# A change to a kernel

A Trainium2 kernel in raw Bass. Each change is traced through the code before it is run; then its result is given, and at the end why.

## The inputs

The reference program's inputs, by name, type and shape:

~~~text
x: float32 [2, 1024, 256]
cond_2048: float32 [2, 512]
itok_S_0_1023: int32 [1024]
cond_1024: float32 [2, 256]
mask_BxSx1_fk1: float32 [2, 1024, 1]
mask_BxS_ff1: float32 [2, 1024]
L0_cond_ln_w: float32 [256]
L0_cond_ln_b: float32 [256]
L0_cond_Wq: float32 [256, 256]
L0_cond_bq: float32 [256]
L0_cond_Wk: float32 [256, 256]
L0_cond_bk: float32 [256]
L0_cond_Wv: float32 [256, 256]
L0_cond_bv: float32 [256]
L0_cond_W_emb: float32 [512, 512]
L0_cond_b_emb: float32 [512]
L0_cond_ln2_w: float32 [256]
L0_cond_ln2_b: float32 [256]
L0_cond_W_out: float32 [256, 256]
L0_cond_b_out: float32 [256]
L1_cond_W_ada: float32 [512, 768]
L1_cond_b_ada: float32 [768]
L1_cond_gamma: float32 [256]
L1_cond_beta: float32 [256]
L1_cond_W_in: float32 [256, 1024]
L1_cond_conv_w: float32 [512, 1, 4]
L1_cond_conv_b: float32 [512]
L1_cond_W_xp: float32 [512, 96]
L1_cond_W_dt: float32 [64, 512]
L1_cond_b_dt: float32 [512]
L1_cond_A_log: float32 [512, 16]
L1_cond_D_param: float32 [512]
L1_cond_W_out: float32 [512, 256]
L2_cond_norm1_g: float32 [256]
L2_cond_norm1_b: float32 [256]
L2_cond_norm2_g: float32 [256]
L2_cond_norm2_b: float32 [256]
L2_cond_Wx: float32 [512, 256]
L2_cond_bx: float32 [512]
L2_cond_Wz: float32 [512, 256]
L2_cond_bz: float32 [512]
L2_cond_Wf: float32 [256, 512]
L2_cond_bf: float32 [256]
L2_cond_Wada: float32 [768, 512]
L2_cond_bada: float32 [768]
L2_cond_Wc1: float32 [512, 512]
L2_cond_bc1: float32 [512]
L2_cond_Wc2: float32 [512, 512]
L2_cond_bc2: float32 [512]
L2_cond_Wdbc1: float32 [96, 512]
L2_cond_Wdt1: float32 [512, 64]
L2_cond_bdt1: float32 [512]
L2_cond_Alog1: float32 [512, 16]
L2_cond_Dp1: float32 [512]
L2_cond_Wdbc2: float32 [96, 512]
L2_cond_Wdt2: float32 [512, 64]
L2_cond_bdt2: float32 [512]
L2_cond_Alog2: float32 [512, 16]
L2_cond_Dp2: float32 [512]
L3_cond_norm_w: float32 [256]
L3_cond_norm_b: float32 [256]
L3_cond_q_w: float32 [256, 256]
L3_cond_q_b: float32 [256]
L3_cond_k_w: float32 [256, 256]
L3_cond_k_b: float32 [256]
L3_cond_v_w: float32 [256, 256]
L3_cond_v_b: float32 [256]
L3_cond_emb_w: float32 [512, 512]
L3_cond_emb_b: float32 [512]
L3_cond_sb_norm_w: float32 [256]
L3_cond_sb_norm_b: float32 [256]
L3_cond_out_w: float32 [256, 256]
L3_cond_out_b: float32 [256]
~~~

## The kernel

This version passes the check below. Parts that the changes do not touch are left out, as marked.

~~~python
import concourse.bass as bass
from concourse import mybir
from contextlib import ExitStack
F32 = mybir.dt.float32
BF16 = mybir.dt.bfloat16
I32 = mybir.dt.int32
U32 = mybir.dt.uint32
ALU = mybir.AluOpType
ACT = mybir.ActivationFunctionType
AX = mybir.AxisListType
NB, S, D, E = 2, 1024, 256, 512
NT = NB * S // 128
TB = S // 128
NS, NR = 16, 64
# ... lines 15 to 19 left out
    def up(self, key=None):
        self.n += self.step
        if key is not None:
            self.value[key] = self.n
        return self.sem, self.step
    def at(self, key):
        return self.sem, self.value.get(key, 0) if Sig.counting else self.value[key]
    def now(self):
        return self.sem, self.n
# ... lines 29 to 32 left out
    def wait_ge(self, sem, value):
        if value > self.had.get(sem, 0):
            self.had[sem] = value
            self.eng.wait_ge(sem, value)
# ... lines 37 to 41 left out
class Banks:
    place, given = {}, {}
    def __init__(self, first=0, n=8, width=1):
        self.first, self.n, self.width, self.at, self.held = first, n, width, 0, [[] for _ in range(n)]
    def restart(self):
        self.at, self.held = 0, [[] for _ in range(self.n)]
    def follow(self, other, slots):
        self.at, self.held = 0, [[key for i in some for key in other.held[i]] for some in slots]
    def seek(self, i):
        self.at = i
# ... lines 52 to 57 left out
    def give(self, key, *marks):
        self.given[key] = list(marks)
# ... lines 60 to 73 left out
def program(nc, T, out):
    with ExitStack() as ctx:
# ... lines 76 to 113 left out
        spread, scaled, formed = sig("b_diagonal"), sig("scaled_by_b"), sig("u_formed")
# ... lines 115 to 138 left out
        def col(name, j=0, n=1):
            o = COLS[name][0] + j
            return COL[:, o:o + n]
# ... lines 142 to 144 left out
        banks = Banks()
        def bank(key):
            return PS[:, banks.place.get(key, 0), :]
# ... lines 148 to 150 left out
        def norm_v(e, w, tag, src, dst, tiles, wait):
# ... lines 152 to 158 left out
            for i in tiles:
                e.tensor_scalar(dst(i), src(i), MV[:, i, 0:1], RS[:, i:i + 1], ALU.subtract, ALU.mult).then_inc(*dve.up((tag, i)))
        def moments_v(e, w, tag, tiles):
# ... lines 162 to 166 left out
            e.tensor_scalar(VE[:, a:b], MV[:, a:b, 1], EPS, None, ALU.add).then_inc(*dve.up((tag, "var")))
# ... lines 168 to 183 left out
        def turn_s(e, w, tag, dst, chunks, func, scale, bias):
            for c in chunks:
                for h in range(2):
                    w.wait_ge(*pe.at((tag, c, h)))
                    e.activation(dst(h, c), bank((tag, c, h)), func, scale=scale(h, c // 2), bias=bias(h, c // 2)).then_inc(*act.up((tag, c, h)))
# ... lines 189 to 194 left out
        def tokens_t(e, w, key, lhs, nk, wt, bias, tiles, ring=banks):
# ... lines 196 to 215 left out
        def column_mods_v(e, w, layer, bias, wn, bn):
# ... lines 217 to 219 left out
            for m, at in orders(layer):
                e.tensor_scalar(MT[:, m, :], o[:, 2 * m:2 * m + 2], col(bias, at // 128), None, ALU.add).then_inc(*dve.up())
            banks.give(("mods", layer), dve.now())
            w.wait_ge(*dve.now())
            e.tensor_scalar(MT[:, 0:2, :], MT[:, 0:2, :], 1.0, None, ALU.add).then_inc(*dve.up())
            w.wait_ge(*dve.now())
            for h in range(2):
                e.tensor_scalar(GH[:, layer, 0, h, :], MT[:, h, :], col(wn, h), None, ALU.mult).then_inc(*dve.up())
                e.scalar_tensor_tensor(out=GH[:, layer, 1, h, :], in0=MT[:, h, :], scalar=col(bn, h), in1=MT[:, 2 + h, :],
                                       op0=ALU.mult, op1=ALU.add).then_inc(*dve.up(("gh", layer)))
# ... lines 230 to 246 left out
        def row_sum_v(e, w, n):
# ... lines 248 to 250 left out
            e.tensor_tensor(o[:, a:b], bank(("rows", n))[0:2, 0:b - a], WR[:, a:b], ALU.add).then_inc(*dve.up())
            banks.give(("rows", n), dve.now())
        def row_mods_v(e, w):
# ... lines 254 to 256 left out
            for g in range(2):
                e.scalar_tensor_tensor(out=MW[:, 256 * (g + 1):256 * (g + 2)], in0=WR[:, 512:768], scalar=1.0, in1=WR[:, 1024 + 256 * g:1280 + 256 * g],
                                       op0=ALU.add, op1=ALU.mult).then_inc(*dve.up())
            w.wait_ge(*dve.now())
            e.tensor_tensor(MW[:, 512:768], MW[:, 512:768], WR[:, 256:512], ALU.add).then_inc(*dve.up("row_mods"))
        def modulations_v(e, w):
# ... lines 263 to 265 left out
            e.tensor_scalar(negA[:, :, :], negA[:, :, :], -1.0, None, ALU.mult).then_inc(*dve.up("neg_a"))
# ... lines 267 to 286 left out
        def first_sp(e, w):
# ... lines 288 to 311 left out
            e.dma_start(W2[:, 3968:7040], T["wzc"][:, 0:3072]).then_inc(*transfer("wzc0").up(0))
# ... lines 313 to 317 left out
        def first_p(e, w):
# ... lines 319 to 330 left out
            for i in range(0, NT, 4):
                e.tensor_tensor(X[:, i:i + 4, :], X[:, i:i + 4, :], BO.unsqueeze(1).broadcast_to([128, 4, D]), ALU.add).then_inc(*pool.up("x_bias"))
# ... lines 333 to 402 left out
        def first_s(e, w):
            w.wait_ge(*transfer("cols").at(0))
            e.activation(sc[:, :, :], col("c", 0, 8).rearrange("p (k b) -> p k b", k=4), ACT.Silu).then_inc(*act.up("silu_c"))
            turn_s(e, w, "xn", lambda h, c: XN[:, h, c * 512:(c + 1) * 512], range(4), ACT.Identity, lambda h, b: col("l0w", h), lambda h, b: col("l0b", h))
            for b in range(NB):
                for h in range(2):
                    j, kt = 2 * h + b, KT[:, h, b * S:(b + 1) * S]
                    w.wait_ge(*dve.at(("kmax", b, h)))
                    e.activation(kt, kt, ACT.Exp, bias=kmax[:, j:j + 1], accum_out=ksum[:, j:j + 1]).then_inc(*act.up(("kexp", b, h)))
            for i in range(0, NT, 2):
                for j in (i, i + 1):
                    w.wait_ge(*pe.at(("qv", j)))
                    e.activation(V0[:, j, :], bank(("qv", j))[:, 256:512], ACT.Copy, scale=col("mask", j)).then_inc(*act.up(("v", j)))
                w.wait_ge(*dve.at(("qsub", i + 1)))
                q3 = Q0[:, i:i + 2, :].rearrange("p i (g e) -> p (i g) e", e=32)
                e.activation(q3, q3, ACT.Exp).then_inc(*act.up(("qexp", i)))
# ... lines 419 to 421 left out
            for c in range(4):
                for h in range(2):
                    w.wait_ge(*pe.at(("qt", c, h)))
                    e.activation(QT[:, h, c * 512:(c + 1) * 512], bank(("qt", c, h)), ACT.Copy).then_inc(*act.up(("qt", c, h)))
# ... lines 426 to 430 left out
            for n, name in enumerate(("l1A", "l2A1", "l2A2")):
                e.activation(negA[:, n, :], col(name, 0, 64), ACT.Exp).then_inc(*act.up("exp_a"))
# ... lines 433 to 435 left out
        def first_v(e, w):
# ... lines 437 to 444 left out
            e.tensor_scalar(MB, MB, 1.0, BIG, ALU.subtract, ALU.mult).then_inc(*dve.up())
            w.wait_ge(*dve.now())
            w.wait_ge(*transfer("cols").at(0))
            for b in range(NB):
                for h in range(2):
                    for c in (2 * b, 2 * b + 1):
                        w.wait_ge(*pe.at(("k", b, h, c)))
                        e.scalar_tensor_tensor(out=KT[:, h, c * 512:(c + 1) * 512], in0=bank(("k", b, h, c)), scalar=col("l0bk", h),
                                               in1=MB[:, b, (c % 2) * 512:(c % 2 + 1) * 512], op0=ALU.add, op1=ALU.add).then_inc(*dve.up())
# ... lines 454 to 459 left out
            for i in range(0, NT + 2, 2):
                for j in (i, i + 1) if i < NT else ():
# ... lines 462 to 470 left out
                    e.tensor_tensor(q3, b3, m.unsqueeze(2).broadcast_to([128, 8, 32]), ALU.add).then_inc(*dve.up(("qsub", j)))
# ... lines 472 to 479 left out
                e.tensor_reduce(qsum, q3, AX.X, ALU.add).then_inc(*dve.up())
# ... lines 481 to 483 left out
                e.tensor_tensor(q3, q3, qsum.unsqueeze(2).broadcast_to([128, 16, 32]), ALU.mult).then_inc(*dve.up(("qn", i)))
            column_mods_v(e, w, 0, "l0be", "l0w2", "l0b2")
            for b in range(NB):
                for h in range(2):
                    j = 2 * h + b
                    w.wait_ge(*pe.at(("att", b, h)))
                    e.scalar_tensor_tensor(out=ATT[:, j, :], in0=bank(("att", b, h))[:, 0:128], scalar=ksum[:, j:j + 1], in1=bmask[:, :],
                                           op0=ALU.mult, op1=ALU.mult).then_inc(*dve.up(("att", b, h)))
# ... lines 492 to 498 left out
            for b in range(NB):
                for i in range(b * TB, b * TB + TB, 2):
                    w.wait_ge(*pe.at(("o0", i)))
                    e.tensor_tensor(X[:, i:i + 2, :], X[:, i:i + 2, :], pair(("o0", i)), ALU.add).then_inc(*dve.up())
# ... lines 503 to 510 left out
                for i in tiles:
                    e.tensor_scalar(XG[b][:, i % TB, :], X[:, i, :], MV[:, i, 0:1], RS[:, i:i + 1], ALU.subtract, ALU.mult).then_inc(*dve.up((("ln1", b), i)))
        WK = 26640
        DUD = area(29712, 2, 4, 512)
        diag = W2[:, 8064:8576].rearrange("p (m n) -> p m n", m=4)
        spare = small[:, 200:201]
        Bt = small[:, 8:136].rearrange("p (i s) -> p i s", s=NS)
        CAR = small[:, 136:200]
        XD, XD2 = area(WK, S), area(WK + S, S)
# ... lines 520 to 524 left out
        class Run:
            def __init__(self, q, U, DT, DUT, n, rev, more, wxp, wdt, bdt, dcol):
                self.q, self.U, self.DT, self.DUT, self.n, self.rev = q, U, DT, DUT, n, rev
                self.wxp, self.wdt, self.bdt, self.dcol = wxp, wdt, bdt, dcol
                self.H = [more[1][:, 0:1024].rearrange("p (a b) -> p a b", a=2)] + [area(WK + 3072 + 1024 * j, 2, 512) for j in range(4)]
                self.G = [more[0][:, 512 * j:512 * (j + 1)] for j in range(4)] + [more[1][:, 1024:1536], more[1][:, 1536:2048]]
                self.order = (1, 0) if rev else (0, 1)
                self.steps = [(ci, s) for ci in self.order for s in range(NS)]
# ... lines 533 to 541 left out
                     (area(10240, 2048), area(12288, 2048)) if n else (w2all if b else area(0, 2048), area(4096, 2048)),
                     Wdbc[n], Wdt[n], ("l2bdt1", "l2bdt2")[n], ("l2D1", "l2D2")[n]) for b in range(NB) for n in range(2)]
        def project_xd_t(e, w, r, c, ready):
# ... lines 545 to 551 stand in the diff
        def turn_du_t(e, w, r, p, j):
            o = take(w, ("dut", r.q, p, j))
            w.wait_ge(*dve.at(("du", r.q, p)))
            for m in range(4):
                t = e.transpose(o[:, m * 128:(m + 1) * 128], DUD[:, p, m, j * 128:(j + 1) * 128], ident[:, :])
            t.then_inc(*pe.up(("dut", r.q, p, j)))
        def inputs_t(e, w, r, ready, more, begun=False):
            q = r.q
            if not begun:
                banks.seek(4)
                project_xd_t(e, w, r, r.order[0], ready)
            more(0)
            banks.seek(5)
# ... lines 565 to 571 stand in the diff
                for j in range(4):
# ... lines 573 to 620 stand in the diff
            w.wait_ge(*pe.at(("dut", r.q, 0, j)))
            e.activation(g, bank(("dut", r.q, 0, j)), ACT.Copy, scale=b).then_inc(*scaled.up((r.q, 0, j)))
        def copy_du_s(e, w, r, p, j):
# ... lines 624 to 636 stand in the diff
            return (dve if first_state(r, j)[2] else act).at(("dut", r.q, 0, j))
# ... lines 638 to 665 stand in the diff
        def second_half(w, r):
# ... lines 667 to 673 stand in the diff
            w.wait_ge(*transfer(f"c_store{q}").at(0))
            w.wait_ge(*dve.at(("du", q, 0)))
            for k in range(32):
                ci, s = r.steps[k]
                if k >= 2:
                    w.wait_ge(*weighed.at((q, 2 * (k - 2) + 1)))
                e.dma_start(CB[k % 2], scrc[q][s:s + 1, ci * 512:(ci + 1) * 512].partition_broadcast(128)).then_inc(*transfer(f"c_load{k % 2}").up((q, k)))
# ... lines 681 to 684 left out
        def take_s(e, w, r, p, j, y):
            w.wait_ge(*added.at((r.q, PAIRS_N // 2 * (p + 1) - 1)))
            e.activation(y(4 * r.order[p] + j), PS[:, j, :], ACT.Copy).then_inc(*act.up(("took", r.q, p, j)))
        def take_v(e, w, r, p, j, y):
            o = y(4 * r.order[p] + j)
            w.wait_ge(*added.at((r.q, PAIRS_N // 2 * (p + 1) - 1)))
            if r.n == 2:
# ... lines 692 to 698 stand in the diff
                k, dt = divmod(i, 4)
                if k < 32:
                    ci = r.steps[k][0]
                    if ci == r.order[1]:
                        second_half(w, r)
# ... lines 704 to 710 stand in the diff
                        for j in range(4):
                            t = e.matmul(o[:, j * 128:(j + 1) * 128], r.DUT[:, 4 * ci + j, dt * 128:(dt + 1) * 128], DB[k // 2 % 2][:, j, :],
# ... lines 713 to 719 stand in the diff
            def open_y(ci, j):
                if (ci, j) in opened:
                    return False
                opened.add((ci, j))
                if ci == r.order[0]:
                    w.wait_ge(*(dve if j < 2 else act).at(("dut", q, 1, j)))
# ... lines 726 to 728 left out
            def add_up(pair):
                ci = r.steps[pair // 2][0]
                w.wait_ge(*weighed.at((q, pair)))
                for dt in (pair % 2 * 2, pair % 2 * 2 + 1):
                    for j in range(4):
                        t = e.matmul(PS[:, j, dt * 128:(dt + 1) * 128], r.H[pair % HS][:, dt % 2, j * 128:(j + 1) * 128], ident[:, :],
                                     start=open_y(ci, j), stop=True, is_transpose=True, skip_group_check=True)
                t.then_inc(*added.up((q, pair)))
            def add_skip(ci, n):
                dt, j = divmod(n, 4)
                w.wait_ge(*dve.at(("diag", q)))
                e.matmul(PS[:, j, dt * 128:(dt + 1) * 128], r.U[:, dt, ci * 512 + j * 128:ci * 512 + (j + 1) * 128], diag[:, dt, :],
                         start=open_y(ci, j), stop=True, skip_group_check=True)
            for i in range(3):
                form_u(i)
            for i in range(UNITS):
                k, dt = divmod(i, 4)
                ci, s = r.steps[k]
# ... lines 747 to 754 stand in the diff
            for pair in range(PAIRS_N - 3, PAIRS_N):
                if pair == PAIRS_N - 1 and back:
                    back(0)
                add_up(pair)
                if pair == PAIRS_N - 3 and early:
                    early()
            if back:
                back(1)
        def run_s(e, w, r, y, more, early=None):
            q = r.q
            def scale_b(k, j):
                if k < 32:
                    ci, s = r.steps[k]
                    if 2 * k + j >= 6:
                        w.wait_ge(*formed.at((q, 4 * ((2 * k + j - 6) // 4 * 2) + 3)))
                    if ci == r.order[1]:
                        second_half(w, r)
                    e.activation(r.G[(2 * k + j) % 6], r.DUT[:, 4 * ci + j, :], ACT.Copy, scale=Bt[:, 4 * ci + j, s:s + 1]).then_inc(*scaled.up((q, k, j)))
            def spread_b(k, j):
                if k < 32:
                    ci, s = r.steps[k]
                    if k >= 4:
                        w.wait_ge(*formed.at((q, 4 * (k - 4) + 3)))
                    e.activation(DB[k // 2 % 2][:, j, :], ident[:, :], ACT.Copy, scale=Bt[:, 4 * ci + j, s:s + 1]).then_inc(*spread.up((q, k, j)))
            def keep(pair):
                k, h = divmod(pair, 2)
                ci, s = r.steps[k]
                if ci == r.order[0]:
                    w.wait_ge(*scanned.at((q, 2 * pair + 1)))
                    e.activation(CAR[:, 4 * s + 2 * h:4 * s + 2 * h + 2], r.H[pair % HS][:, :, 0 if r.rev else 511], ACT.Copy).then_inc(*carried.up((q, pair)))
            def decay(i):
                k, dt = divmod(i, 4)
# ... lines 787 to 793 stand in the diff
            w.wait_ge(*dve.at("neg_a"))
# ... lines 795 to 808 stand in the diff
                k, dt = divmod(i, 4)
                if i == TAKEN_AT + 1:
                    for j in range(4):
# ... lines 812 to 823 left out
            if early:
                early()
            for j in range(4):
# ... lines 827 to 833 stand in the diff
                    if not by_scalar(r, p, j):
                        take_v(e, w, r, p, j, y)
            for i in range(UNITS):
                k, dt = divmod(i, 4)
# ... lines 838 to 843 stand in the diff
                    w.wait_ge(*pe.at(("dut", q, 1, 3)))
                w.wait_ge(*decayed.at((q, i)))
                w.wait_ge(*formed.at((q, i)))
                if i >= 2 * HS:
                    w.wait_ge(*added.at((q, i // 2 - HS)))
                init = 0.0
                if ci == r.order[1]:
                    w.wait_ge(*carried.at((q, 2 * s + dt // 2)))
                    init = CAR[:, 4 * s + dt:4 * s + dt + 1]
                h, a, u = (v[:, ::-1] if r.rev else v for v in (r.H[i // 2 % HS][:, dt % 2, :], A_B[i % 4], PS[:, 4 + i % 4, :]))
                e.tensor_tensor_scan(h, a, u, init, ALU.mult, ALU.add).then_inc(*scanned.up((q, i)))
            if back:
                back(0)
            take_y(1)
            if back:
                back(1)
            for j in range(4):
                banks.give(("last y", q, j), took(r, 1, j))
                banks.give(("last u", q, j), scanned.at((q, UNITS - 4 + j)))
        def run_p(e, w, r):
            q = r.q
            for pair in range(PAIRS_N):
# ... lines 866 to 871 left out
                e.tensor_tensor(h, h, CB[k % 2].unsqueeze(1).broadcast_to([128, 2, 512]), ALU.mult).then_inc(*weighed.up((q, pair)))
        def turn_back_t(e, w, r, p, y):
            c = r.order[p]
            for m in range(4):
                o = take(w, ("back", r.q, p, m))
                for j in range(4):
                    w.wait_ge(*took(r, p, j))
                    t = e.transpose(o[:, j * 128:(j + 1) * 128], y(4 * c + j)[:, m * 128:(m + 1) * 128], ident[:, :])
                t.then_inc(*pe.up(("back", r.q, p, m)))
        def turn_back_v(e, w, r, p, dst, gates):
            o = slice(r.order[p] * 512, (r.order[p] + 1) * 512)
            for m in range(4):
                w.wait_ge(*pe.at(("back", r.q, p, m)))
                e.tensor_tensor(dst[:, m, o], bank(("back", r.q, p, m)), gates[:, m, o], ALU.mult).then_inc(*dve.up(("back", r.q, p, m)))
                banks.give(("back", r.q, p, m), dve.now())
        Wzs = W2[:, 3968:4992].rearrange("p (k n) -> p k n", k=4)
# ... lines 888 to 907 stand in the diff
        def fuse_v(e, w, n):
            w.wait_ge(*pe.at(("bzc", n)))
            b4 = bank(("bzc", n))[:, 0:8].rearrange("p (j e) -> p j e", e=2)
            e.tensor_tensor(Bzc[:, 4 * n:4 * n + 4], b4[:, :, 0], col(("l2bc1", "l2bc2")[n], 0, 4), ALU.add).then_inc(*dve.up(("bzc", n)))
            banks.give(("bzc", n), dve.now())
# ... lines 913 to 915 left out
        def moments2_v(e, w, b):
            w.wait_ge(*dve.now())
            stats_v(e, ("ln2a", b), lambda i: X[:, b * TB + i, :], range(TB))
# ... lines 919 to 925 stand in the diff
                e.tensor_scalar(SK[:, i, :], X[:, b * TB + i, :], MV[:, i, 0:1], RS[:, i:i + 1], ALU.subtract, ALU.mult).then_inc(*dve.up())
            w.wait_ge(*dve.now())
            e.tensor_tensor(SK, SK, G2[:, b:b + 1, :].broadcast_to([128, TB, D]), ALU.mult).then_inc(*dve.up())
            w.wait_ge(*dve.now())
            e.tensor_tensor(SK, SK, H2[:, b:b + 1, :].broadcast_to([128, TB, D]), ALU.add).then_inc(*dve.up())
# ... lines 931 to 937 left out
        ZT = area(0, 4, S)
        Y1 = [area(4096, 4, E), area(8192, 4, E)]
        YD1 = area(10240, 4, S)
# ... lines 941 to 943 left out
        def y1(i):
            return Y1[i // 4][:, i % 4, :]
        def layer1_sp(e, w):
            store_c_sp(e, w, runs[0])
            w.wait_ge(*act.at(("wzc", 0)))
            w.wait_ge(*dve.at(("bzc", 0)))
            e.dma_start(w2all, T["wzc"][:, 3072:5120]).then_inc(*transfer("wzc1").up(0))
# ... lines 951 to 954 left out
            w.wait_ge(*pe.at(("bt", 1, 1)))
# ... lines 956 to 972 left out
        def layer1_t(e, w):
            for b in range(NB):
                r = runs[b]
                w.wait_ge(*transfer(f"gather1_{b}").at(0))
                banks.seek(0)
# ... lines 978 to 980 left out
                    for c in range(2):
                        w.wait_ge(*act.at(("ht", 2 * b + c, 1)))
                        project_t(e, w, ("xm", b, m, c), lambda k, m: W_in[:, k, m * 128:(m + 1) * 128], 2, m, lambda k: HT[:, k, c * 512:(c + 1) * 512])
# ... lines 984 to 991 stand in the diff
        def layer1_s(e, w):
            for b in range(NB):
                r = runs[b]
# ... lines 995 to 1000 left out
                for m in range(4):
                    for c in range(2):
                        w.wait_ge(*pe.at(("xm", b, m, c)))
                        e.activation(XM[:, m, 3 + c * 512:3 + (c + 1) * 512], bank(("xm", b, m, c)), ACT.Copy).then_inc(*act.up(("xm", b, m, c)))
                        banks.give(("xm", b, m, c), act.now())
                for m, gates in enumerate(((), (0, 1), (2,), (3, 4, 5, 6, 7))):
                    w.wait_ge(*dve.at(("conv", b, m)))
                    e.activation(r.U[:, m, :], ACC[:, m, :], ACT.Silu, bias=col("l1cb", m)).then_inc(*act.up(("u", b, m)))
                    for i in gates:
                        n, c = divmod(i, 2)
                        w.wait_ge(*pe.at(("z", b, n, c)))
# ... lines 1012 to 1019 stand in the diff
                if b:
                    w.wait_ge(*pe.at(("yg", 0, 6)))
                e.memset(XM[:, :, 0:3], 0.0).then_inc(*dve.up())
                w.wait_ge(*dve.now())
                for m in range(4):
                    w.wait_ge(*act.at(("xm", b, m, 1)))
                    e.tensor_scalar(ACC[:, m, :], XM[:, m, 0:S], col("l1cw", 4 * m), None, ALU.mult).then_inc(*dve.up())
                    for j in range(1, 4):
                        w.wait_ge(*dve.now())
                        e.scalar_tensor_tensor(out=ACC[:, m, :], in0=XM[:, m, j:j + S], scalar=col("l1cw", 4 * m + j), in1=ACC[:, m, :],
                                               op0=ALU.mult, op1=ALU.add).then_inc(*dve.up(("conv", b, m)))
                def add_first():
# ... lines 1032 to 1040 stand in the diff
                for j in range(0, TB, 2):
                    w.wait_ge(*pe.at(("yg", b, j)))
                    e.tensor_tensor(YG(b)[:, j:j + 2, :], pair(("yg", b, j)), gate1[:, b:b + 1, :].broadcast_to([128, 2, D]), ALU.mult).then_inc(*dve.up(("yg", b, j)))
                    banks.give(("yg", b, j), dve.now())
        def fill_ones(e, v):
            e.activation(v, ones[96:102, 0:1].broadcast_to([6, v.shape[1]]), ACT.Copy, scale=1.0 + 16256 / 2 ** 23).then_inc(*act.up("ones"))
        XH3 = [area(16384, TB, D), area(32768, TB, D)]
        Wx = w2(1792, 2, 512)
        Wf = w2(2816, 4, 256)
        MX = area(2048, 4, S)
# ... lines 1051 to 1064 stand in the diff
            w.wait_ge(*act.at(("wzc", n)))
            for m, c in jobs:
                w.wait_ge(*act.at((("xs", b), c, 1)))
                project_t(e, w, ("z2", b, n, m, c), lambda k, m: Wzc[n][:, k, m * 128:(m + 1) * 128], 2, m, lambda k: XS[:, k, c * 512:(c + 1) * 512])
        def z_s(e, w, b, n, jobs):
            w.wait_ge(*dve.at(("bzc", n)))
            for m, c in jobs:
                w.wait_ge(*pe.at(("z2", b, n, m, c)))
                e.activation(Z2[n][:, m, c * 512:(c + 1) * 512], bank(("z2", b, n, m, c)), ACT.Identity,
                             bias=Bzc[:, 4 * n + m:4 * n + m + 1]).then_inc(*act.up(("z2", b, n, c)))
                banks.give(("z2", b, n, m, c), act.now())
        def gates_t(e, w, b, jobs):
            for m, c in jobs:
# ... lines 1078 to 1084 stand in the diff
            w.wait_ge(*act.at(("mx", b)))
            for p, c in enumerate(runs[3 + 2 * b].order):
                g = MX[:, :, c * 512:(c + 1) * 512]
                e.activation(g, g, ACT.Silu).then_inc(*act.up(("gate", b, p)))
        def layer2_sp(e, w):
            w.wait_ge(*pe.at(("yg", 1, 6)))
            e.dma_start(W2[:, 2816:3840], T["w2"][:, 2816:3840]).then_inc(*transfer("wf").up(0))
            for q in range(2, 6):
# ... lines 1093 to 1095 left out
                if q == 5:
                    w.wait_ge(*pe.at(("mx", 1, 1, 1)))
                    e.dma_start(W2[:, 0:2048], T["w3"]).then_inc(*transfer("w3").up(0))
                run_sp(e, w, runs[q])
        def layer2_t(e, w):
            for b in range(NB):
                one, two = runs[2 + 2 * b], runs[3 + 2 * b]
# ... lines 1103 to 1106 left out
                def begin_two():
                    project_xd_t(e, w, two, two.order[0], second_z)
                turn_t(e, w, ("xs", b), lambda i, h: LN2[b][:, i, h * 128:(h + 1) * 128], (0, 1), lambda i: w.wait_ge(*dve.at((("ln2b", b), i))))
# ... lines 1110 to 1118 stand in the diff
                    tokens_t(e, w, ("o2", b, j), lambda k, i: YD2[:, k, i * 128:(i + 1) * 128], 4, lambda k: Wf[:, k, :], "l2bf", (j, j + 1))
        def layer2_s(e, w):
            for b in range(NB):
                one, two = runs[2 + 2 * b], runs[3 + 2 * b]
                def begin_two():
                    w.wait_ge(*scanned.at((one.q, UNITS - 1)))
                    copy_xd_s(e, w, two, two.order[0])
                turn_s(e, w, ("xs", b), lambda h, c: XS[:, h, c * 512:(c + 1) * 512], (0, 1), ACT.Identity,
                       lambda h, _: col("l2g2", h), lambda h, _: col("l2b2", h))
                z_s(e, w, b, 0, z_jobs(0)[0:6])
                inputs_s(e, w, one, lambda part: z_s(e, w, b, 1, z_jobs(1)[PARTS[part]]) if part else z_s(e, w, b, 0, z_jobs(0)[6:8]))
                w.wait_ge(*dve.at("x1"))
                run_s(e, w, one, y2, lambda part: z_s(e, w, b, 1, z_jobs(1)[PARTS[part]]), begin_two)
                w.wait_ge(*taken.at((2 + 2 * b, 1, 1)))
                w.wait_ge(*added.at((2 + 2 * b, PAIRS_N - 1)))
                inputs_s(e, w, two, lambda part: gates_s(e, w, b, GATES[PARTS[part]]), True)
                run_s(e, w, two, y2, lambda part: gates_s(e, w, b, GATES[PARTS[part]]))
                open_gates_s(e, w, b)
                if b:
                    w.wait_ge(*pe.at(("back", 5, 1, 3)))
                    fill_ones(e, W2[96:102, 7440:8464])
                    fill_ones(e, A[96:102, 24576:32768])
        def layer2_v(e, w):
            for b in range(NB):
                SK = skip_tiles(b)
                def add_second():
                    w.wait_ge(*transfer("gather2_1").at(0))
                    e.tensor_tensor(X[:, TB:NT, :], X[:, TB:NT, :], YR[1], ALU.add).then_inc(*dve.up("x1"))
# ... lines 1147 to 1157 left out
                for j in (4, 6, 0, 2):
                    v, x = SK[:, j:j + 2, :], X[:, b * TB + j:b * TB + j + 2, :]
                    w.wait_ge(*pe.at(("o2", b, j)))
                    e.tensor_tensor(v, v, pair(("o2", b, j)), ALU.add).then_inc(*dve.up())
                    banks.give(("o2", b, j), dve.now())
                    w.wait_ge(*dve.now())
                    e.tensor_tensor(v, v, gate2[:, b:b + 1, :].broadcast_to([128, 2, D]), ALU.mult).then_inc(*dve.up())
                    w.wait_ge(*dve.now())
                    e.tensor_tensor(x, x, v, ALU.add).then_inc(*dve.up(("x2", b)))
# ... lines 1167 to 1234 left out
        def front_s(e, w, job):
            if isinstance(job, int):
                w.wait_ge(*pool.at("v_ones"))
                w.wait_ge(*pe.at(("v3", job)))
                e.activation(v4[:, job, :, 0:16], bank(("v3", job))[:, 0:256].rearrange("p (h e) -> p h e", e=16), ACT.Copy,
                             scale=col("maskf", job)).then_inc(*act.up(("v3", job)))
                banks.give(("v3", job), act.now())
            elif job[4]:
# ... lines 1243 to 1245 left out
                e.activation(QK[n][:, h, (2 * b + c) * 512:(2 * b + c + 1) * 512], bank(key), ACT.Identity,
                             bias=col(("l3bq", "l3bk")[n], h)).then_inc(*act.up(key))
# ... lines 1248 to 1298 left out
        def max_rows_v(e, w, k):
            w.wait_ge(*dve.at(("part", k)))
# ... lines 1301 to 1329 left out
        def ahead_v(e, w, i, halves=(0, 1)):
            if 0 in halves and rows_due(i) is not None:
                max_rows_v(e, w, rows_due(i))
            if i < len(items):
                k, nt = items[i]
                for c in halves:
                    q = c * TB + nt
                    w.wait_ge(*pe.at(("trial", k, nt, c)))
                    if k >= 2:
                        w.wait_ge(*dve.at(("part", k - 2)))
                    e.tensor_reduce(NM[:, k % 2, q:q + 1], bank(("trial", k, nt, c)), AX.X, ALU.max, negate=True).then_inc(*dve.up(("trial", k, nt, c)))
                    banks.give(("trial", k, nt, c), dve.now())
                if nt == TB - 1 and c == 1:
                    w.wait_ge(*dve.now())
                    e.tensor_tensor(MN[:, k % 2, 0:TB], NM[:, k % 2, 0:TB], NM[:, k % 2, TB:2 * TB], ALU.min).then_inc(*dve.up(("part", k)))
# ... lines 1345 to 1389 left out
        def normalise_v(e, w, u):
            b, g = units[u]
            y = Yt[:, b * TB:(b + 1) * TB, HQ * 16 * g:HQ * 16 * (g + 1)].rearrange("p q (j e) -> p q j e", j=HQ)
            for c in range(2):
# ... lines 1394 to 1400 left out
                e.tensor_tensor(y[:, 4 * c:4 * c + 4], f4[:, :, :, 0:16], r.unsqueeze(3).broadcast_to([128, 4, HQ, 16]), ALU.mult).then_inc(*dve.up(("y3", u)))
# ... lines 1402 to 1415 left out
        def tail_v(e, w, b, n):
            if n == 0:
# ... lines 1418 to 1421 left out
                for half in LAST:
                    w.wait_ge(*pool.at((("lny3", half[0]), "rsqrt")))
                    for i in half:
                        e.tensor_scalar(Yt[:, i, :], Yt[:, i, :], MV[:, i, 0:1], RS[:, i:i + 1], ALU.subtract, ALU.mult).then_inc(*dve.up(("lny3", b, i)))
            if n >= 2:
# ... lines 1427 to 1429 left out
                e.tensor_tensor(X[:, i:i + 2, :], X[:, i:i + 2, :], pair(("o3", i)), ALU.add).then_inc(*dve.up(("x3", i)))
# ... lines 1431 to 1461 left out
        def layer3_p(e, w):
# ... lines 1463 to 1475 left out
            for i in range(0, NT, 4):
                e.tensor_tensor(X[:, i:i + 4, :], X[:, i:i + 4, :], BO3.unsqueeze(1).broadcast_to([128, 4, D]), ALU.add).then_inc(*pool.up("x3_bias"))
            for u, mt, last in steps():
                for j in range(HQ):
                    ahead_p(e, w, LEAD + 32 * u + 4 * mt + j)
                if u == 4 and mt == 7:
                    tail_p(e, w, 0, 0)
                    w.wait_ge(*pool.at((("lny3", 0), "rsqrt")))
                    for i in range(TB):
                        e.tensor_scalar(Yt[:, i, :], Yt[:, i, :], MV[:, i, 0:1], RS[:, i:i + 1], ALU.subtract, ALU.mult).then_inc(*pool.up(("lny3", 0, i)))
# ... lines 1486 to 1625 left out
        def _(e):
            tensor(e, Waits(e))
        @block.scalar
        def _(e):
            scalar(e, Waits(e))
        @block.vector
        def _(e):
            vector(e, Waits(e))
        @block.gpsimd
        def _(e):
            gpsimd(e, Waits(e))
        @block.sync
        def _(e):
# ... lines 1639 to 1696 left out
~~~

## The check

Each version is built for the chip and then run in the instruction-level simulator with its race detector on. The run must end, and the outputs must be finite and agree with the reference within bounds. A version can fail by a data race, a semaphore race, a deadlock, NaN or inf, wrong values, a read of memory that it has not written, or a refusal by the build. The simulator fills memory that was never written with NaN and refuses most reads of bytes that still belong to an earlier tile. The race detector takes semaphore waits and drains, with what follows from them, as order. Queue order serves between TensorE's matmuls and transposes, except in the row-tile case below; on another engine it does not order a compute instruction's write after an earlier compute instruction's read, whatever the distance. It also counts as data races, when nothing orders them, two engines on one PSUM bank and 32-partition quadrant, reads included; two matmuls from different row tiles of one tiling mode into one bank and quadrant; and two Pool instructions in which different Q7 cores both read or both write the same 16 partitions, the cores being counted from each operand's start partition. A wait on an engine's compute instruction covers its earlier compute instructions. Most reads of SBUF or PSUM bytes last written under another tensor's name are refused, padding included.

## Change 1, to the kernel above

~~~diff
--- before.py
+++ after.py
@@ -545,7 +545,7 @@
             ready(c)
             project_t(e, w, ("xd", r.q, c), lambda k, m: r.wxp[:, k, :], 4, 0, lambda k: r.U[:, k, c * 512:(c + 1) * 512], M=96)
         def project_dt_t(e, w, r, c):
-            w.wait_ge(*act.at(("xd_twin", r.q, c)))
+            w.wait_ge(*(act if c == r.order[0] else dve).at(("xd_twin", r.q, c)))
             for m in range(4):
                 o, h, x = take(w, ("dt", r.q, m, c)), slice(m % 2 * 64, m % 2 * 64 + 64), XD2 if m % 2 else XD
                 e.matmul(o, r.wdt[h, m * 128:(m + 1) * 128], x[h, c * 512:(c + 1) * 512], start=True, stop=True).then_inc(*pe.up(("dt", r.q, m, c)))
@@ -565,7 +565,7 @@
             project_dt_t(e, w, r, r.order[0])
             project_xd_t(e, w, r, r.order[1], ready)
             more(1)
-            banks.seek(3)
+            banks.seek(4)
             project_dt_t(e, w, r, r.order[1])
             for c in r.order:
                 o = take(w, ("bt", q, c))
@@ -573,48 +573,49 @@
                     t = e.transpose(o[:, j * 128:j * 128 + 96], XD[0:96, (4 * c + j) * 128:(4 * c + j + 1) * 128], ident[0:96, 0:96])
                 t.then_inc(*pe.up(("bt", q, c)))
             more(2)
-            banks.seek(4)
+            banks.seek(0)
             for j in range(4):
                 turn_du_t(e, w, r, 0, j)
-            more(3)
-            banks.seek(0)
         def copy_xd_s(e, w, r, c):
             w.wait_ge(*pe.at(("xd", r.q, c)))
             e.activation(XD[0:96, c * 512:(c + 1) * 512], bank(("xd", r.q, c))[0:96, :], ACT.Copy).then_inc(*act.up(("xd", r.q, c)))
             e.activation(XD2[64:128, c * 512:(c + 1) * 512], bank(("xd", r.q, c))[0:64, :], ACT.Copy).then_inc(*act.up(("xd_twin", r.q, c)))
             banks.give(("xd", r.q, c), act.now())
+        def decline_s(e, w, r, p, d):
+            g = DUD[:, p, 2 * d:2 * d + 2, :]
+            w.wait_ge(*act.at(("abs", r.q, 2 * d + 1, r.order[p])))
+            e.activation(g, g, ACT.Exp, scale=-1.0).then_inc(*act.up(("exp", r.q, p, d)))
+        def log_s(e, w, r, p, d):
+            g = DUD[:, p, 2 * d:2 * d + 2, :]
+            w.wait_ge(*act.at(("exp", r.q, p, d)))
+            e.activation(g, g, ACT.Ln, bias=1.0).then_inc(*act.up(("ln", r.q, p, d)))
         def inputs_s(e, w, r, more, begun=False):
             q = r.q
-            def size(p):
-                for m in range(4):
+            def size(p, d):
+                for m in range(2 * d, 2 * d + 2):
                     w.wait_ge(*pe.at(("dt", q, m, r.order[p])))
                     e.activation(DUD[:, p, m, :], bank(("dt", q, m, r.order[p])), ACT.Abs, bias=col(r.bdt, m)).then_inc(*act.up(("abs", q, m, r.order[p])))
-            def decline(p):
-                w.wait_ge(*act.at(("abs", q, 3, r.order[p])))
-                e.activation(DUD[:, p, :, :], DUD[:, p, :, :], ACT.Exp, scale=-1.0).then_inc(*act.up(("exp", q, p)))
-            def log(p):
-                w.wait_ge(*act.at(("exp", q, p)))
-                e.activation(DUD[:, p, :, :], DUD[:, p, :, :], ACT.Ln, bias=1.0).then_inc(*act.up(("ln", q, p)))
             if not begun:
                 copy_xd_s(e, w, r, r.order[0])
             more(0)
             if not begun:
                 e.preload_act_table_set("natural_log_exp_and_others")
-            size(0)
-            decline(0)
-            copy_xd_s(e, w, r, r.order[1])
-            log(0)
+            size(0, 0)
+            decline_s(e, w, r, 0, 0)
+            size(0, 1)
+            log_s(e, w, r, 0, 0)
+            decline_s(e, w, r, 0, 1)
+            log_s(e, w, r, 0, 1)
             more(1)
-            size(1)
+            size(1, 0)
+            size(1, 1)
             for c in r.order:
                 w.wait_ge(*pe.at(("bt", q, c)))
                 e.activation(Bt[:, 4 * c:4 * c + 4, :], bank(("bt", q, c)).rearrange("p (j e) -> p j e", j=4)[:, :, 64:80], ACT.Copy).then_inc(*act.up(("bt", q, c)))
                 banks.give(("bt", q, c), act.now())
-            decline(1)
-            log(1)
             more(2)
         def first_state(r, j):
-            return r.G[j], Bt[:, 4 * r.order[0] + j, 0:1], r.q >= 2 and j >= 2
+            return r.G[j], Bt[:, 4 * r.order[0] + j, 0:1], j < 2
         def scale_du_s(e, w, r, j):
             g, b, _ = first_state(r, j)
             w.wait_ge(*act.at(("bt", r.q, r.order[0])))
@@ -624,13 +625,15 @@
             w.wait_ge(*pe.at(("dut", r.q, p, j)))
             e.activation(r.DUT[:, 4 * r.order[p] + j, :], bank(("dut", r.q, p, j)), ACT.Copy).then_inc(*act.up(("dut", r.q, p, j)))
             banks.give(("dut", r.q, p, j), act.now())
-        def scale_du_v(e, w, r, j):
-            g, b, _ = first_state(r, j)
-            w.wait_ge(*act.at(("bt", r.q, r.order[0])))
-            w.wait_ge(*pe.at(("dut", r.q, 0, j)))
-            e.tensor_scalar(g, bank(("dut", r.q, 0, j)), b, None, ALU.mult).then_inc(*dve.up(("scaled", r.q, j)))
+        def copy_xd_v(e, w, r, c):
+            w.wait_ge(*pe.at(("xd", r.q, c)))
+            e.tensor_copy(XD[0:96, c * 512:(c + 1) * 512], bank(("xd", r.q, c))[0:96, :]).then_inc(*dve.up(("xd", r.q, c)))
+            e.tensor_copy(XD2[64:128, c * 512:(c + 1) * 512], bank(("xd", r.q, c))[0:64, :]).then_inc(*dve.up(("xd_twin", r.q, c)))
+            banks.give(("xd", r.q, c), dve.now())
         def copy_du_v(e, w, r, p, j):
             w.wait_ge(*pe.at(("dut", r.q, p, j)))
+            if p == 0:
+                w.wait_ge(*scaled.at((r.q, 0, j)))
             e.tensor_copy(r.DUT[:, 4 * r.order[p] + j, :], bank(("dut", r.q, p, j))).then_inc(*dve.up(("dut", r.q, p, j)))
             banks.give(("dut", r.q, p, j), dve.now())
         def first_copied(r, j):
@@ -638,28 +641,31 @@
         def first_half(w, r):
             for j in range(4):
                 w.wait_ge(*first_copied(r, j))
-        def inputs_v(e, w, r, meanwhile=None, late=None):
+        def relu_v(e, w, r, p):
+            c = r.order[p]
+            for m in range(4):
+                w.wait_ge(*act.at(("abs", r.q, m, c)))
+                e.tensor_scalar(r.DT[:, m, c * 512:(c + 1) * 512], bank(("dt", r.q, m, c)), col(r.bdt, m), 0.0, ALU.add, ALU.max).then_inc(*dve.up(("relu", r.q, m, c)))
+                banks.give(("dt", r.q, m, c), dve.now())
+        def delta_v(e, w, r, p, d):
+            c = r.order[p]
+            g, t, u = DUD[:, p, 2 * d:2 * d + 2, :], r.DT[:, 2 * d:2 * d + 2, c * 512:(c + 1) * 512], r.U[:, 2 * d:2 * d + 2, c * 512:(c + 1) * 512]
+            w.wait_ge(*dve.at(("relu", r.q, 2 * d + 1, c)))
+            w.wait_ge(*act.at(("ln", r.q, p, d)))
+            e.tensor_tensor(t, t, g, ALU.add).then_inc(*dve.up(("delta", r.q, p, d)))
+            w.wait_ge(*dve.at(("delta", r.q, p, d)))
+            e.tensor_tensor(g, t, u, ALU.mult).then_inc(*dve.up(("du", r.q, p)))
+        def inputs_v(e, w, r, meanwhile=None):
             q = r.q
             for m in range(4):
                 e.tensor_scalar(diag[:, m, :], ident[:, :], col(r.dcol, m), None, ALU.mult).then_inc(*dve.up(("diag", q)))
-            for p, c in enumerate(r.order):
-                o = slice(c * 512, (c + 1) * 512)
-                for m in range(4):
-                    w.wait_ge(*act.at(("abs", q, m, c)))
-                    e.tensor_scalar(r.DT[:, m, o], bank(("dt", q, m, c)), col(r.bdt, m), 0.0, ALU.add, ALU.max).then_inc(*dve.up(("relu", q, c)))
-                    banks.give(("dt", q, m, c), dve.now())
-                if meanwhile and p == 0:
-                    meanwhile()
-                w.wait_ge(*dve.at(("relu", q, c)))
-                w.wait_ge(*act.at(("ln", q, p)))
-                e.tensor_tensor(r.DT[:, :, o], r.DT[:, :, o], DUD[:, p, :, :], ALU.add).then_inc(*dve.up(("delta", q, p)))
-                w.wait_ge(*dve.at(("delta", q, p)))
-                e.tensor_tensor(DUD[:, p, :, :], r.DT[:, :, o], r.U[:, :, o], ALU.mult).then_inc(*dve.up(("du", q, p)))
-            if late:
-                late()
-            for j in range(4):
-                if first_state(r, j)[2]:
-                    scale_du_v(e, w, r, j)
+            if meanwhile:
+                meanwhile()
+            relu_v(e, w, r, 0)
+            copy_xd_v(e, w, r, r.order[1])
+            for d in range(2):
+                delta_v(e, w, r, 0, d)
+            relu_v(e, w, r, 1)
             for j in range(4):
                 if first_state(r, j)[2]:
                     copy_du_v(e, w, r, 0, j)
@@ -667,7 +673,8 @@
             w.wait_ge(*act.at(("dut", r.q, 1, 3)))
             w.wait_ge(*dve.at(("dut", r.q, 1, 1)))
         def store_c_sp(e, w, r):
-            w.wait_ge(*act.at(("xd", r.q, r.order[1])))
+            w.wait_ge(*act.at(("xd", r.q, r.order[0])))
+            w.wait_ge(*dve.at(("xd", r.q, r.order[1])))
             e.dma_start(scrc[r.q], XD[80:96, :]).then_inc(*transfer(f"c_store{r.q}").up(0))
         def run_sp(e, w, r):
             q = r.q
@@ -692,7 +699,7 @@
                 e.tensor_tensor(o, o, PS[:, j, :], ALU.add).then_inc(*taken.up((r.q, p, j)))
             else:
                 e.tensor_copy(o, PS[:, j, :]).then_inc(*taken.up((r.q, p, j)))
-        def run_t(e, w, r, back=None, early=None):
+        def run_t(e, w, r, back=None, early=None, more=None):
             q = r.q
             opened = set()
             def form_u(i):
@@ -704,7 +711,10 @@
                     if i >= 4:
                         w.wait_ge(*scanned.at((q, i - 4)))
                     else:
-                        w.wait_ge(*first_copied(r, i))
+                        w.wait_ge(*act.at(("abs", q, i, r.order[1])))
+                        w.wait_ge(*dve.at(("relu", q, i, r.order[1])))
+                    if k == 1:
+                        first_half(w, r)
                     o = PS[:, 4 + i % 4, :]
                     if k % 2:
                         w.wait_ge(*spread.at((q, k, 3)))
@@ -713,7 +723,7 @@
                                          start=True, stop=True)
                     else:
                         for j in range(4):
-                            w.wait_ge(*(dve.at(("scaled", q, j)) if k == 0 and first_state(r, j)[2] else scaled.at((q, k, j))))
+                            w.wait_ge(*scaled.at((q, k, j)))
                         for j in range(4):
                             t = e.transpose(o[:, j * 128:(j + 1) * 128], r.G[(2 * k + j) % 6][:, dt * 128:(dt + 1) * 128], ident[:, :])
                     t.then_inc(*formed.up((q, i)))
@@ -747,8 +757,13 @@
                 if dt % 2 and i >= 7:
                     add_up((i - 7) // 2)
                 form_u(i + 3)
-                if 1 <= i < 5:
-                    turn_du_t(e, w, r, 1, i - 1)
+                if i == 0 and more:
+                    banks.seek(0)
+                    more(3)
+                if i == 4:
+                    banks.seek(0)
+                    for j in range(4):
+                        turn_du_t(e, w, r, 1, j)
                 if 3 <= s < 11 and dt % 2:
                     add_skip(ci, 2 * (s - 3) + dt // 2)
             banks.at, banks.held = 4, [[("last y", q, j)] for j in range(4)] + [[("last u", q, j)] for j in range(4)]
@@ -787,7 +802,7 @@
                 ci, s = r.steps[k]
                 if i >= 4:
                     w.wait_ge(*scanned.at((q, i - 4)))
-                w.wait_ge(*dve.at(("delta", q, r.order.index(ci))))
+                w.wait_ge(*dve.at(("delta", q, r.order.index(ci), 1)))
                 e.activation(A_B[i % 4], r.DT[:, dt, ci * 512:(ci + 1) * 512], ACT.Exp, scale=negA[:, r.n, dt * 16 + s:dt * 16 + s + 1]).then_inc(*decayed.up((q, i)))
             w.wait_ge(*transfer(f"c_store{q}").at(0))
             w.wait_ge(*pe.at(("bt", q, r.order[1])))
@@ -795,14 +810,16 @@
             for i in range(4):
                 decay(i)
             for j in range(4):
-                if not first_state(r, j)[2]:
-                    scale_du_s(e, w, r, j)
+                scale_du_s(e, w, r, j)
             for j in range(4):
                 if not first_state(r, j)[2]:
                     copy_du_s(e, w, r, 0, j)
             w.wait_ge(*act.at(("bt", q, r.order[1])))
             for j in range(4):
                 spread_b(1, j)
+            for d in range(2):
+                decline_s(e, w, r, 1, d)
+                log_s(e, w, r, 1, d)
             more(3)
             first_half(w, r)
             for i in range(UNITS):
@@ -827,7 +844,7 @@
                 if by_scalar(r, 1, j):
                     take_s(e, w, r, 1, j, y)
         TAKEN_AT = 71
-        def run_v(e, w, r, y, back=None):
+        def run_v(e, w, r, y, back=None, late=None):
             q = r.q
             def take_y(p):
                 for j in range(4):
@@ -838,6 +855,11 @@
                 ci, s = r.steps[k]
                 if i == TAKEN_AT:
                     take_y(0)
+                if i == 4:
+                    if late:
+                        late()
+                    for d in range(2):
+                        delta_v(e, w, r, 1, d)
                 if i in (5, 6):
                     copy_du_v(e, w, r, 1, i - 5)
                 if i == 6:
@@ -888,20 +910,21 @@
         Wcs = w2(4992, 4, 512)
         Wzc = [w2(7040, 2, 512), w2(3968, 2, 512)]
         Bzc = small[:, 0:8]
-        def fuse_t(e, w, n):
+        def fuse_t(e, w, n, m):
             w.wait_ge(*transfer(("wzc0", "wzc1")[n]).at(0))
-            for m in range(2):
+            if m < 2:
                 o = take(w, ("wzc", n, m))
                 for k in range(4):
                     t = e.matmul(o, Wzs[:, k, m * 128:(m + 1) * 128], Wcs[:, k, :], start=k == 0, stop=k == 3)
                 t.then_inc(*pe.up(("wzc", n, m)))
+                return
             o = take(w, ("bzc", n))
             for j in range(4):
                 for k in range(4):
                     t = e.matmul(o[:, 2 * j:2 * j + 2], Wcs[:, k, j * 128:(j + 1) * 128], col("l2bz", k, 2), start=k == 0, stop=k == 3)
             t.then_inc(*pe.up(("bzc", n)))
         def fuse_s(e, w, n):
-            w.wait_ge(*pe.at(("bzc", n)))
+            w.wait_ge(*pe.at(("wzc", n, 1)))
             for m in range(2):
                 e.activation(Wzc[n][:, m, :], bank(("wzc", n, m)), ACT.Copy).then_inc(*act.up(("wzc", n)))
                 banks.give(("wzc", n, m), act.now())
@@ -919,7 +942,7 @@
             moments_v(e, w, ("ln2a", b), range(TB))
         def norm2_v(e, w, b):
             SK = skip_tiles(b)
-            w.wait_ge(*act.at(("wzc", 1)))
+            w.wait_ge(*pe.at(("bzc", 1)))
             w.wait_ge(*transfer(f"mods{b}").at(0))
             w.wait_ge(*pool.at((("ln2a", b), "rsqrt")))
             for i in range(TB):
@@ -984,8 +1007,8 @@
                 for m in range(4):
                     for c in range(2):
                         project_t(e, w, ("z", b, m, c), lambda k, m: W_in[:, k, 512 + m * 128:640 + m * 128], 2, m, lambda k: HT[:, k, c * 512:(c + 1) * 512])
-                inputs_t(e, w, r, lambda c: w.wait_ge(*act.at(("u", b, 3))), lambda part: fuse_t(e, w, b) if part == 2 else None)
-                run_t(e, w, r, lambda p: turn_back_t(e, w, r, p, y1))
+                inputs_t(e, w, r, lambda c: w.wait_ge(*act.at(("u", b, 3))), lambda part: fuse_t(e, w, b, part - 1) if part else None)
+                run_t(e, w, r, lambda p: turn_back_t(e, w, r, p, y1), None, lambda part: fuse_t(e, w, b, part - 1))
                 for j in range(0, TB, 2):
                     w.wait_ge(*dve.at(("back", b, j // 4, 3)))
                     tokens_t(e, w, ("yg", b, j), lambda k, i: YD1[:, k, i * 128:(i + 1) * 128], 4, lambda k: W_out[:, k, :], None, (j, j + 1))
@@ -1012,8 +1035,8 @@
                         e.activation(ZT[:, n, c * 512:(c + 1) * 512], bank(("z", b, n, c)), ACT.Silu).then_inc(*act.up(("z", b)))
                         banks.give(("z", b, n, c), act.now())
                 w.wait_ge(*transfer("mods_out").at(0))
-                inputs_s(e, w, r, lambda part: None)
-                run_s(e, w, r, y1, lambda part: fuse_s(e, w, b))
+                inputs_s(e, w, r, lambda part: fuse_s(e, w, b) if part == 2 else None)
+                run_s(e, w, r, y1, lambda part: None)
         def layer1_v(e, w):
             for b in range(NB):
                 r = runs[b]
@@ -1032,9 +1055,9 @@
                     w.wait_ge(*transfer("gather2_0").at(0))
                     e.tensor_tensor(X[:, 0:TB, :], X[:, 0:TB, :], YR[0], ALU.add).then_inc(*dve.up())
                     moments2_v(e, w, 0)
-                inputs_v(e, w, r, add_first if b else None, lambda: fuse_v(e, w, b))
+                inputs_v(e, w, r, add_first if b else None)
                 w.wait_ge(*act.at(("z", b)))
-                run_v(e, w, r, y1, lambda p: turn_back_v(e, w, r, p, YD1, ZT))
+                run_v(e, w, r, y1, lambda p: turn_back_v(e, w, r, p, YD1, ZT), lambda: fuse_v(e, w, b))
                 if b:
                     norm2_v(e, w, 0)
                 w.wait_ge(*transfer(f"mods{b}").at(0))
@@ -1051,14 +1074,14 @@
         YD2 = area(6144, 4, S)
         YT2 = area(22528, TB, E)
         XS = area(2048, 2, S)
-        GATES = [(m, c) for m in (2, 3, 0, 1) for c in range(2)]
+        GATES = [(m, c) for c in range(2) for m in (2, 3, 0, 1)]
         def y2(i):
             return YT2[:, i, :]
         def norm3_v(e, w, b):
             norm_v(e, w, ("ln3", b), lambda i: X[:, i, :], lambda i: XH3[b][:, i % TB, :], range(b * TB, (b + 1) * TB), lambda i: None)
         def norm3_p(e, w, b):
             norm_p(e, w, ("ln3", b), range(b * TB, (b + 1) * TB))
-        PARTS = (slice(0, 0), slice(0, 1), slice(1, 4), slice(4, 8))
+        PARTS = (slice(0, 0), slice(0, 2), slice(2, 4), slice(4, 8))
         def z_jobs(n):
             return [(m, c) for c in runs[2 + n].order for m in range(4)]
         def z_t(e, w, b, n, jobs):
@@ -1078,7 +1101,7 @@
                 project_t(e, w, ("mx", b, m, c), lambda k, m: Wx[:, k, m * 128:(m + 1) * 128], 2, m, lambda k: XS[:, k, c * 512:(c + 1) * 512])
         def gates_s(e, w, b, jobs):
             for m, c in jobs:
-                w.wait_ge(*pe.at(("mx", b, m, c) if m >= 2 else ("mx", b, 1, 1)))
+                w.wait_ge(*pe.at(("mx", b, m if m >= 2 else 1, c)))
                 e.activation(MX[:, m, c * 512:(c + 1) * 512], bank(("mx", b, m, c)), ACT.Identity, bias=col("l2bx", m)).then_inc(*act.up(("mx", b)))
                 banks.give(("mx", b, m, c), act.now())
         def open_gates_s(e, w, b):
@@ -1110,9 +1133,9 @@
                 z_t(e, w, b, 0, z_jobs(0)[0:6])
                 w.wait_ge(*transfer("w2").at(0))
                 inputs_t(e, w, one, first_z, lambda part: z_t(e, w, b, 1, z_jobs(1)[PARTS[part]]) if part else z_t(e, w, b, 0, z_jobs(0)[6:8]))
-                run_t(e, w, one, None, begin_two)
+                run_t(e, w, one, None, begin_two, lambda part: z_t(e, w, b, 1, z_jobs(1)[PARTS[part]]))
                 inputs_t(e, w, two, second_z, lambda part: gates_t(e, w, b, GATES[PARTS[part]]), True)
-                run_t(e, w, two, lambda p: turn_back_t(e, w, two, p, y2))
+                run_t(e, w, two, lambda p: turn_back_t(e, w, two, p, y2), None, lambda part: gates_t(e, w, b, GATES[PARTS[part]]))
                 w.wait_ge(*transfer("wf").at(0))
                 for j in (4, 6, 0, 2):
                     w.wait_ge(*dve.at(("back", 3 + 2 * b, 0 if j >= 4 else 1, 3)))
~~~

### Trace

1. Hunks in order.
   - `project_dt_t` waits `act` or `dve` for `xd_twin`.
   - `inputs_t` seeks 4 instead of 3 for the second dt group, and 0 for the first `turn_du_t`; `more(3)` goes.
   - `inputs_s` is split into halves `d` (`size`, `decline_s`, `log_s`); `first_state` gives the DUT copy of j < 2 to Vector.
   - `scale_du_v` becomes `copy_xd_v`; `copy_du_v` adds a wait on `scaled`.
   - `inputs_v` is split into `relu_v` and `delta_v`; `store_c_sp` waits on both engines.
   - `run_t` gains `more`, new bank waits in `form_u`, and `turn_du_t` for p=1 at i == 4.
   - `run_s` and `run_v` take the second-half softplus and delta.
   - `fuse_t` does one job per call; `fuse_s` waits `("wzc", n, 1)`; `norm2_v` waits `bzc`.
   - `layer1_t`, `layer1_s`, `layer1_v` and `layer2_t` pass the new callbacks; `GATES` is reordered and `PARTS` is re-cut.

2. XD writers. `copy_xd_s` writes the columns of `r.order[0]` and `copy_xd_v` those of `r.order[1]`. Is the second dt group ordered after the Vector copies? `(act if c == r.order[0] else dve).at(("xd_twin", r.q, c))` waits for the later of the two copies, and a wait on an engine's compute instruction covers its earlier compute instructions. The bt transposes follow on TensorE, so both halves of XD are covered. `store_c_sp` waits on both writers by name. This closes. The Vector copies read a single PSUM input and write SBUF, which is legal.

3. Does the Vector copy wait for something that waits for it? `inputs_v` runs `relu_v(e, w, r, 0)` first, which needs `abs` of half 0 from Scalar, which needs the first dt group on TensorE. That group depends on Scalar's own `copy_xd_s` and on the releases of the banks it takes, which do not need this Vector copy. `project_xd_t` for `r.order[1]` comes after it without needing Vector's deltas. The chain has no cycle, so this closes.

4. Bank numbers for layer 1, b=0, by hand. Consecutive takes advance the ring by one, modulo 8; `form_u` confirms it by pairing dt m=i of `r.order[1]` with bank 4+i.
   - `banks.seek(4)`: `xd` of the first half in bank 4, then `more(0)`, which does nothing here.
   - `banks.seek(5)`: four dt in 5, 6, 7, 0; `xd` of the second half in bank 1.
   - `more(1)`: `fuse_t(e, w, b, 0)` takes `("wzc", 0, 0)` in bank 2.
   - `banks.seek(4)`: four dt in 4, 5, 6, 7.
   - two bt in 0 and 1.
   - `more(2)`: `fuse_t(e, w, b, 1)` takes `("wzc", 0, 1)`, again in bank 2.
   Bank 3 is skipped. For comparison, the old order put the three fuse outputs in 1, 2 and 3 after bt in 7 and 0, so they were all in distinct banks.

5. Who releases bank 2 between the two takes? The only printed release is in `fuse_s`: `banks.give(("wzc", n, m), act.now())`, after the activation for m=0. That activation stands behind `w.wait_ge(*pe.at(("wzc", n, 1)))`, the first line of `fuse_s`. So `take(w, ("wzc", 0, 1))` on TensorE must wait for an Act instruction that itself waits for the last matmul of `("wzc", 0, 1)`. Is `take` really waiting on the earlier occupant? Its body is left out, but the class keeps `held` keys per bank and `given` marks per key, and the whole ring's reuse protection rests on that; nothing else printed protects the dt banks from the retake of 5, 6 and 7 in step 4.

6. Could another instruction break the cycle? The call is `inputs_s(e, w, r, lambda part: fuse_s(e, w, b) if part == 2 else None)`, so `fuse_s` runs once per b, after both bt copies. Those bt copies only need the transposes that precede `more(2)` on TensorE, so Scalar reaches the wait and stops. TensorE stops at its wait before issuing `("wzc", 0, 1)`. TensorE's matmuls run in program order, so no later one can pass. Neither engine moves. If `take` did not wait instead, the second fuse group would overwrite the first before its evacuation, which would be another failure; the `held` machinery points to the wait.

7. Layer 2 does the same with z jobs: `more(1)` takes two jobs in banks 2 and 3, `more(2)` two more in 2 and 3. `z_s` waits per job and gives per job, and its part 1 runs at `more(1)` on Scalar, before part 2. Each retake finds an independent release, so that use is sound. The fault belongs to the fuse callbacks, whose evacuation waits for both outputs.

8. Remaining places, briefly. `form_u` for i < 4 writes bank 4+i after both `abs` and `relu` of dt m=i, which closes the bank reads on both engines. Scaling and copying of `dut` j < 2 are on different engines; `w.wait_ge(*scaled.at((r.q, 0, j)))` separates the two bank reads. `delta_v` for p=1 waits `ln` from `log_s`, which Scalar issues before its unit loop; `decay` waits on `delta` with d=1, which covers d=0. The second `turn_du_t` at i == 4 waits for `du` of p=1, which Vector issues at its own i == 4 after scans 0 to 3; those need `formed` 0 to 3, issued earlier on TensorE. `fuse_v` in `late` needs `bzc`, which TensorE issues at i == 0. None of these forms a cycle.

9. Weighing. The deadlock of steps 4 to 6 is reached in layer 1's first batch, on every schedule, since it follows from bank positions and two waits. No race or unwritten read was found before it. The forecast is that TensorE halts at the take of bank 2 for `("wzc", 0, 1)` while Scalar halts at `pe.at(("wzc", 0, 1))`. The remaining doubt lies in the unprinted body of `take`.

Verdict before the run: it deadlocks (chance of passing: 5 in 100).

### Result

The version deadlocked.

~~~text
DeadlockException: Deadlock detected!
simulate(): machine quiescent with 42 timeline(s) still parked — deadlock:
  core 0 I-12797: parked on SemWait { wait: SyncWait { sync_type: semaphore, id: 100, ant_name: Some("psum_filled"), wait_mode: sem_ge_imm, wait_value: Some(116), wait_reg: None }, receive_overhead_ns: 8 }
  core 0 I-17633: parked on SemWait { wait: SyncWait { sync_type: semaphore, id: 100, ant_name: Some("psum_filled"), wait_mode: sem_ge_imm, wait_value: Some(117), wait_reg: None }, receive_overhead_ns: 11 }
  core 0 I-22633: parked on SemWait { wait: SyncWait { sync_type: semaphore, id: 108, ant_name: Some("scanned"), wait_mode: sem_ge_imm, wait_value: Some(2), wait_reg: None }, receive_overhead_ns: 8 }
  core 0 I-24225: parked on SemWait { wait: SyncWait { sync_type: semaphore, id: 101, ant_name: Some("scalar_done"), wait_mode: sem_ge_imm, wait_value: Some(114), wait_reg: None }, receive_overhead_ns: 0 }
  core 0 I-592: parked on SemWait { wait: SyncWait { sync_type: semaphore, id: 101, ant_name: Some("scalar_done"), wait_mode: sem_ge_imm, wait_value: Some(113), wait_reg: None }, receive_overhead_ns: 29 }
[cut]
~~~

## Trying a fix

Steps 4 to 6 found this. `scalar_done` 113 is bank 2's release and 114 Sync's `act.at(("wzc", 0))`; Scalar's `psum_filled` 116 is `("wzc", 0, 1)`, Vector's 117 the next `dut`. `Wzc[1]` overlays `Wzs`, so the joint wait must stay; `("wzc", n, 1)` needs bank 3.

~~~diff
--- before.py
+++ after.py
@@ -914,4 +914,5 @@
             w.wait_ge(*transfer(("wzc0", "wzc1")[n]).at(0))
             if m < 2:
+                banks.seek(2 + m)
                 o = take(w, ("wzc", n, m))
                 for k in range(4):
~~~

Banks 2 and 3 now hold the two products, so TensorE issues both before Scalar's evacuation, and `dut` 2 and 3 wait for releases that need nothing later. The seeks after `more(1)` and `more(2)` make the new position harmless. A second fault may have been hidden: in batch 1 `meanwhile` now precedes `copy_xd_v`, and the transfer it awaits is issued in left-out lines, perhaps behind `("bt", 1, 1)`. A pass is somewhat more likely than not. Chance of passing: 66 in 100.

The patched version passed the check.

The run confirms that separate banks remove the deadlock and that the feared wait of `meanwhile` before `copy_xd_v` does no harm; that worry was a guess at left-out lines. That `Wzc[1]` overlays `Wzs` rests on the left-out `w2`, and no run tested it. Bank 3 is not strictly needed, as the try says: another bank would serve if the releases of its earlier occupants need nothing that comes after the take. The patch cures the fault and keeps the whole change. `dut` 3 now waits for the m=1 copy by its own bank; in change 1 `dut` 2, ahead of it on TensorE, would have waited for that copy. The patched version was not run on a chip.

## Why change 1 failed

The deciding rule, from code and message: an output may not retake a bank whose release stands behind a wait on that output. In the first kernel `fuse_s` also waited for every output, but one `fuse_t` call took banks 1, 2 and 3. A chip would be expected to hang too: the Trainium skill's page "Debugging Trainium Hangs" names unsatisfiable semaphore waits as a cause.

The trace in hindsight. The forecast was right, and steps 4 to 6 decided it. One sentence of step 5 is false: the second dt group also waits for Vector's `xd_twin`, which follows `relu_v(e, w, r, 0)`, and that waited for each `abs`, so printed waits do protect the retake of 5, 6 and 7; the verdict does not rest on it. Step 3 is also wrong that `inputs_v` runs `relu_v(e, w, r, 0)` first: the `diag` products and, where given, `meanwhile` come before it; its finding of no cycle holds, since the patched version passes. Step 5 rested on the left-out body of `take`; the parked wait on `scalar_done` 113 and the one-line `seek` that passes settle that it waits. Step 7's clearance of the z jobs and step 8's clearance of the later `form_u`, `delta_v` and `turn_du_t` waits are borne out, since the patched version keeps those lines and passes. Step 7 left out the gate jobs of run `two`, which take banks 2 and 3 in the same way, with part 1 evacuated first.

To carry over. When a group of ring-allocated PSUM outputs is split across calls with seeks between them, replay the bank numbers. If two outputs share a bank, check that no wait ahead of the first one's release requires the second.
